# A change to a kernel

A Trainium2 kernel in raw Bass. Each change is traced through the code before it is run; then its result is given, and at the end why.

## The inputs

From the reference program:

~~~python
kernel_name = 'mk_xattn_ffn_d2_seqx_r8_52d185'
~~~

The reference program's inputs, by name, type and shape:

~~~text
x: float32 [4, 256, 256]
ctx_512: float32 [4, 256, 64]
mask_SxS2_bk1: bool [256, 256]
mask_BxS2_bf0: bool [4, 256]
L0_xattn_Wq: float32 [2048, 256]
L0_xattn_w_kc_q: float32 [16, 128, 192]
L0_xattn_w_kc_kv: float32 [16, 128, 64]
L0_xattn_W_qr: float32 [16, 192, 64]
L0_xattn_W_kr: float32 [16, 64, 64]
L0_xattn_Wo: float32 [256, 2048]
L0_ffn_w_fc: float32 [1024, 256]
L0_ffn_w_proj: float32 [256, 1024]
L1_xattn_Wq: float32 [64, 64]
L1_xattn_bq: float32 [64]
L1_xattn_Wk: float32 [64, 64]
L1_xattn_bk: float32 [64]
L1_ffn_w_router: float32 [256]
L1_ffn_b_router: float32 []
L1_ffn_norm1_w: float32 [256]
L1_ffn_wv: float32 [256, 256]
L1_ffn_bv: float32 [256]
L1_ffn_wo: float32 [256, 256]
L1_ffn_norm2_w: float32 [256]
L1_ffn_w_gate: float32 [256, 704]
L1_ffn_w_up: float32 [256, 704]
L1_ffn_w_down: float32 [704, 256]
~~~

## The kernel

This version passes the check below. Parts that the changes do not touch are left out, as marked.

~~~python
from contextlib import ExitStack
import concourse.bass as bass
from concourse import mybir
ALU = mybir.AluOpType
ACT = mybir.ActivationFunctionType
AX = mybir.AxisListType.X
F32 = mybir.dt.float32
F32R = mybir.dt.float32r
BF16 = mybir.dt.bfloat16
U16 = mybir.dt.uint16
U8 = mybir.dt.uint8
ABSMAX = bass.bass_isa.ReduceOp.absmax
P = 128
B, S, D = 4, 256, 256
TOK = B * S
NT = TOK // P
DK = D // P
H, K, DC, DCQ, R = 16, 128, 64, 192, 64
PAIRS = H // 2
RT = 2 * DCQ // P
CH = 512
FF0 = 4 * D
FT0 = FF0 // P
FF1 = 704
FT1 = -(-FF1 // P)
# ... lines 26 to 66 stand in the diff
W8_PIECES = 2 * DK * FF0 // PIECE
C_WQ = 0
# ... lines 69 to 75 left out
A_ID = 0
# ... lines 77 to 79 left out
B_CQ = 0
# ... lines 81 to 84 left out
def build(nc, x, ctx_t, ctx_n, blob, const_a, const_b, wq1_t, wk1_t, attn_mask, key_mask,
          w_fc_t, w_proj_t, small, w_router, wv_t, wo, w_gate, w_up, w_down, out):
    with ExitStack() as ctx:
        def sb(name, shape, dt=F32):
            return ctx.enter_context(nc.sbuf_tensor(name, shape, dt))
# ... lines 90 to 96 left out
        ktmp = sb("ktmp", [P, TOK])
        weights_only = ctx.enter_context(ExitStack())
# ... lines 99 to 105 stand in the diff
        wfc8 = sb("wfc8", [P, DK, FF0], BF16)
        wpr8 = sb("wpr8", [P, FT0, D], BF16)
# ... lines 108 to 125 left out
        pad = sb("pad", [P, P])[:]
        ones = sb("ones", [P, P])[:]
        wcol = sb("wcol", [P, 1])
        wdiag = sb("wdiag", [P, 2])
        ws = sb("ws", [P, 2])
        wsi = sb("wsi", [P, 2])
        wsi20 = sb("wsi20", [P, 2])
# ... lines 133 to 138 left out
        wd = sb("wd", [P, FT1, D])
        wd_high = sb("wd_high", [P, FT1, D], F32R)
        wd_rest = sb("wd_rest", [P, FT1, D], F32R)
        with ExitStack() as loop_only:
            def part(name, shape, dt=F32R):
# ... lines 144 to 150 stand in the diff
            w1 = [[part(f"w1_{j}_{i}", [P, DK, 2 * DCQ]) for i in range(2)] for j in range(2)]
            wqk = [part(f"wqk_{j}", [P, 2 * P], F32) for j in range(2)]
            uT = [part(f"uT_{j}", [P, CH], F32) for j in range(2)]
# ... lines 154 to 159 stand in the diff
        tail_all = sb("tail_all", [P, 2 * 2 * RT * CH])
        qk1 = sb("qk1", [P, NT, S])
        mbias = sb("mbias", [P, NT, S])
# ... lines 163 to 184 left out
        wst = xn[:].rearrange("p t d -> p (t d)")
        wst2 = ctxT[:].rearrange("p a t -> p (a t)")
# ... lines 187 to 192 left out
        hm = [bf_m[:, 0, :], bf_m[:, 1, :], prob[0][:].rearrange("p a s -> p (a s)").bitcast(BF16)]
        wg = blobs[:, 0:DK * FF1].rearrange("p (a b) -> p a b", a=DK)
        wu = blobs[:, DK * FF1:2 * DK * FF1].rearrange("p (a b) -> p a b", a=DK)
        wvo = cb[:, 0:DK * D].rearrange("p (a b) -> p a b", a=DK)
# ... lines 197 to 206 stand in the diff
        d_id, d_first, shift_ready = sem("d_id"), sem("d_first"), sem("shift_ready")
        ones_ready = sem("ones_ready")
        d_blob = [sem(f"d_blob{i}") for i in range(NBLOB)]
        d_wqk1, d_fc, d_pr, d_ffn1, d_wvo, d_out = (sem(n) for n in
# ... lines 211 to 216 left out
        turned_copied = sem("turned_copied")
        qk_ready, qk_copied = sem("qk_ready"), sem("qk_copied")
        kv_turned, kv_ready, kva_ready = (sem(n) for n in ("kv_turned", "kv_ready", "kva_ready"))
        prep_ready, w1_high, w1_parts = sem("prep_ready"), sem("w1_high"), sem("w1_parts")
        wqk_ready = sem("wqk_ready")
        wkvo_ready = sem("wkvo_ready")
        turned_high = sem("turned_high")
        rot_ready, joined = sem("rot_ready"), sem("joined")
        ctx1_here, q_ready = sem("ctx1_here"), sem("q_ready")
        u_ready, u_copied = sem("u_ready"), sem("u_copied")
        scores_ready, max_ready, probs_ready = sem("scores_ready"), sem("max_ready"), sem("probs_ready")
        probsT_ready, probsT_copied = sem("probsT_ready"), sem("probsT_copied")
        sum_turned, normed, pv_ready, cT_copied = sem("sum_turned"), sem("normed"), sem("pv_ready"), sem("cT_copied")
        attn_ready, x1_ready = sem("attn_ready"), sem("x1_ready")
        wmax_ready, wmax_turned, wdiag_ready = sem("wmax_ready"), sem("wmax_turned"), sem("wdiag_ready")
        wmax_here, wscale_ready, wcast_ready, w8_ready = (sem(n) for n in
# ... lines 233 to 256 left out
        wd_rounded, wd_low, down_taken = sem("wd_rounded"), sem("wd_low"), sem("down_taken")
        ident = ca[:, A_ID:A_ID + P]
        cosq = cb[:, B_CQ:B_CQ + RT * S].rearrange("p (r s) -> p r s", r=RT)
# ... lines 260 to 262 left out
        def w1_parts_of(w, i, folded):
            heads = folded[:, 0:2 * DCQ].rearrange("p (h u n) -> p h u n", h=2, u=2)
            shared = w[:, i, 2 * P:3 * P].rearrange("p (u h n) -> p h u n", u=2, h=2)
            return ((w[:, i, 0:2 * P].rearrange("p (h u n) -> p h u n", h=2, u=2), heads[:, :, :, 0:DC]),
                    (shared, heads[:, :, :, DC:HALF]))
        def w8_piece(j):
            half, lo = j // (W8_PIECES // 2), j % (W8_PIECES // 2) * PIECE
            dst = (wfc8, wpr8)[half][:].rearrange("p a b -> p (a b)")
# ... lines 271 to 277 stand in the diff
            return h_rows[:, t, :]
        def atbuf(t):
# ... lines 280 to 300 left out
        wd_parts = ((slice(0, P), slice(0, WD_CUT[0])), (slice(0, P), slice(WD_CUT[0], WD_CUT[1])),
# ... lines 302 to 304 left out
        def _(sp):
# ... lines 306 to 314 left out
            sp.dma_start(wb[1], blob[1]).then_inc(d_blob[1], 16)
            sp.dma_start(sm[:], small).then_inc(d_small, 16)
            sp.wait_ge(turned, 4)
            sp.dma_start(wst.rearrange("p (k f) -> p k f", k=DK),
                         w_fc_t.rearrange("(k p) f -> p k f", p=P)).then_inc(d_fc, 16)
            sp.wait_ge(kv_ready, 1)
            sp.dma_start(wst2.rearrange("p (k f) -> p k f", k=FT0),
                         w_proj_t.rearrange("(k p) f -> p k f", p=P)).then_inc(d_pr, 16)
            for f in range(NBLOB, PAIRS):
                sp.wait_ge(prep_ready, PREPS * (f - NBLOB + 1))
                sp.dma_start(wb[f % NBLOB], blob[f]).then_inc(d_blob[f % NBLOB], 16)
                if f == NBLOB:
                    blocks = FF1 // P
                    sp.dma_start(wd[:, 0:blocks, :],
                                 w_down[0:blocks * P, :].rearrange("(k p) f -> p k f", p=P)).then_inc(d_ffn1, 16)
                    sp.dma_start(wd[0:FF1 - blocks * P, blocks, :], w_down[blocks * P:FF1, :]).then_inc(d_ffn1, 16)
# ... lines 331 to 337 stand in the diff
            sp.dma_start(mA[:], attn_mask.rearrange("(a p) s -> p a s", p=P)).then_inc(d_mask, 16)
            sp.dma_start(mK[:].rearrange("p b s -> p (b s)"),
                         key_mask.rearrange("(o b) s -> o (b s)", o=1).to_broadcast([P, TOK])).then_inc(d_mask, 16)
            sp.dma_start(wvs[:], wv_t.rearrange("(k p) f -> p k f", p=P)).then_inc(d_wvo, 16)
            sp.dma_start(wos[:], wo.rearrange("(k p) f -> p k f", p=P)).then_inc(d_wvo, 16)
            sp.dma_start(wr[:], w_router.rearrange("(o d) -> o d", o=1).to_broadcast([P, D])).then_inc(d_router, 16)
            out_v = out.rearrange("(t p) d -> p t d", p=P)
            for t in range(NT):
                sp.wait_ge(y_ready, t + 1)
                sp.dma_start(out_v[:, t, :], qk1[:, t, :]).then_inc(d_out, 16)
            sp.wait_ge(d_out, 16 * NT)
        @block.gpsimd
        def _(pool):
            steps = [0]
            def in_order(ins):
                steps[0] += 1
                ins.then_inc(pool_step, 1)
                pool.wait_ge(pool_step, steps[0])
# ... lines 356 to 363 left out
            def join(n, r):
                pool.wait_ge(rot_ready, RT * n + r + 1)
                low, up, rz = rots(n)
                if r == 2:
                    pool.tensor_tensor(rz[:, 0, :], rz[:, 0, :], rz[:, 1, :], ALU.add).then_inc(joined, 1)
                else:
                    pool.tensor_tensor(low[:, r, :], low[:, r, :], up[:, r, :], ALU.add).then_inc(joined, 1)
            def norm_probs(n):
                pool.wait_ge(sum_turned, n + 1)
                p = prob[n % PROBS]
                pool.tensor_tensor(p[:], p[:], rinv[:, n % PROBS, :].unsqueeze(2).to_broadcast([P, 2, S]),
                                   ALU.mult).then_inc(normed, 1)
# ... lines 376 to 392 left out
            pool.tensor_tensor(kv_rows, kv_rows, kt.rearrange("p b a d -> p (b a) d"), ALU.add).then_inc(kva_ready, 1)
            join(0, 0)
            join(0, 1)
            join(0, 2)
# ... lines 397 to 408 stand in the diff
                in_order(pool.memset(bvb[:, k, :], 1.0))
                ins = pool.tensor_scalar(bvb[:, k, :], bvb[:, k, :], sm[:, M_BV + k:M_BV + k + 1], None, ALU.mult)
# ... lines 411 to 462 left out
        def _(act):
# ... lines 464 to 467 left out
            def fold_copy(f, i):
                pW = fold_bank(f, i)
                act.wait_ge(prep_ready, PREPS * f + i + 1)
                if i < 2:
                    for to, src in w1_parts_of(w1[f % 2][0], i, pW):
                        ins = act.copy(to, src)
                    ins.then_inc(w1_high, 1)
                elif i == 2:
                    act.copy(wqk[f % 2][:], pW[:, 0:2 * P]).then_inc(wqk_ready, 1)
                else:
                    act.copy(wkvo[:, f, :], pW[:, 0:D]).then_inc(wkvo_ready, 1)
# ... lines 479 to 482 left out
            for t in range(4, NT):
                act.activation(xn[:, t, :], xs[:, t, :], ACT.Identity, bias=negmean[:, t:t + 1],
                               scale=rstd[:, t:t + 1]).then_inc(norm_ready, 1)
            fold_copy(0, 2)
            turned_copy(2, xnT[0], turned_high, (2, 3))
# ... lines 488 to 494 stand in the diff
            for i in range(2):
                act.wait_ge(kv_turned, i + 1)
                act.copy(ktmp[:, i * CH:(i + 1) * CH], bank[i][:]).then_inc(kv_ready, 1)
            fold_copy(1, 1)
# ... lines 499 to 549 stand in the diff
                else:
                    act.wait_ge(v_first, 1)
                act.activation(steps_x[:, t, :], xn[:, t, :], ACT.Abs, scale=2.0 ** 20).then_inc(m_ready, 1)
            def round_gate(i):
                act.wait_ge(d_gate, 32)
                w, cols = wgu_parts[i]
                act.copy(wgu_high[:, :, cols], w).then_inc(wgu_rounded, 1)
            def qk_copy(b):
                act.wait_ge(qk_ready, 4 + b + 1)
                act.activation(qk1[:, 2 * b:2 * b + 2, :].rearrange("p a s -> p (a s)"), bank[QK_BANK[b]][:], ACT.Copy,
                               scale=float(HK1) ** -0.5).then_inc(qk_copied, 1)
            def x8T_copies(c):
                act.wait_ge(x8T_ready, c + 1)
                for k in range(DK):
                    act.copy(x8T[:, k, c * CH:(c + 1) * CH],
                             bank[4 + 2 * c + k][:].bitcast(BF16)[:, 0:CH]).then_inc(x8T_copied, 1)
# ... lines 566 to 574 left out
            for i in range(2):
                for c in range(2):
                    n = 2 * i + c
                    act.wait_ge(qk_ready, n + 1)
                    act.activation(proj1[:, i, c * CH:(c + 1) * CH], bank[4 + n][0:HK1, :], ACT.Identity,
                                   bias=sm[0:HK1, M_BQ + i:M_BQ + i + 1]).then_inc(qk_copied, 1)
# ... lines 581 to 691 left out
        def _(dve):
            steps = [0]
            def in_order(ins):
                steps[0] += 1
                ins.then_inc(dve_step, 1)
                dve.wait_ge(dve_step, steps[0])
# ... lines 698 to 713 left out
            def w1_low(f, i):
                dve.wait_ge(w1_high, 2 * f + i + 1)
                for (to, src), (high, _) in zip(w1_parts_of(w1[f % 2][1], i, fold_bank(f, i)),
                                                w1_parts_of(w1[f % 2][0], i, fold_bank(f, i))):
                    ins = dve.tensor_tensor(to, src, high.bitcast(F32), ALU.subtract)
                ins.then_inc(w1_parts, 1)
            def turned_low(i):
                dst = (i % 2, slice((i // 2) * CH, (i // 2 + 1) * CH))
                dve.wait_ge(turned_high, i + 1)
                dve.tensor_tensor(xnT[1][:, dst[0], dst[1]], bank[4 + i][:], xnT[0][:, dst[0], dst[1]].bitcast(F32),
                                  ALU.subtract).then_inc(turned_copied, 1)
            def tokens(ap):
# ... lines 726 to 734 stand in the diff
                    dve.wait_ge(u_ready, 2 * (n - 2) + 1)
                if r < 2 and n:
# ... lines 737 to 748 stand in the diff
                    ins = dve.bn_stats(stats[:, t, :], xs[:, t, :])
# ... lines 750 to 773 left out
            dve.tensor_copy(ident16[:], ident).then_inc(ident16_ready, 1)
            def x1_tiles(i):
                t = 2 * i
                dve.wait_ge(attn_ready, i + 1)
                dve.tensor_tensor(xs[:, t:t + 2, :].rearrange("p t d -> p (t d)"), bank[OUT_BANK[i]][:],
                                  xs[:, t:t + 2, :].rearrange("p t d -> p (t d)"), ALU.add).then_inc(x1_ready, 1)
                dve.wait_ge(x1_ready, i + 1)
                for a in range(2):
                    dve.bn_stats(stats[:, t + a, :], xs[:, t + a, :])
                dve.tensor_reduce(spread[:, 0, t:t + 2], xs[:, t:t + 2, :], AX, ALU.max)
                return dve.tensor_reduce(spread[:, 1, t:t + 2], xs[:, t:t + 2, :], AX, ALU.min)
            def wd_part(i):
                p, k = wd_parts[i]
# ... lines 787 to 842 stand in the diff
            dve.wait_ge(attn_ready, B)
            dve.tensor_tensor(xs[:, NT - 2:NT, :].rearrange("p t d -> p (t d)"), bank[OUT_BANK[B - 1]][:],
                              xs[:, NT - 2:NT, :].rearrange("p t d -> p (t d)"), ALU.add).then_inc(x1_ready, 1)
            dve.wait_ge(x1_ready, B)
# ... lines 847 to 1119 left out
        def _(pe):
# ... lines 1121 to 1132 left out
            def prep(f, i):
                if f == 0 and i == 0:
                    pe.wait_ge(d_first, 16)
# ... lines 1136 to 1149 stand in the diff
                        ins = pe.matmul(o[:, h, :, :], w_view(f, C_WQ, D)[:, h, i * P:(i + 1) * P],
                                        w_view(f, C_KCQ, DCQ)[:, h, :].rearrange("p (u n) -> p u n", u=2),
                                        start=True, stop=True)
                elif i == 2:
                    blob_f = wb[f % NBLOB]
                    for r, (lo, hi) in enumerate(((0, DC), (DC, P), (0, P))):
                        at = 0 if r < 2 else P
                        ins = pe.matmul(pW[:, at + lo:at + hi], blob_f[:, C_QR + r * P:C_QR + (r + 1) * P],
                                        blob_f[:, C_KR + lo:C_KR + hi], start=True, stop=True)
                else:
                    for h in range(2):
                        ins = pe.matmul(pW[h * DC:(h + 1) * DC, 0:D], w_view(f, C_KCKV, DC)[:, h, :],
                                        w_view(f, C_WO, D)[:, h, :], start=True, stop=True)
                ins.then_inc(prep_ready, 1)
            def turn_keys():
                pe.wait_ge(kva_ready, 1)
                pe.wait_ge(rot_ready, 2)
# ... lines 1167 to 1172 left out
            def latent_q(m):
                f, c, r = m // QSTEPS, m % QSTEPS // RT, m % RT
                if m % QSTEPS == 0:
# ... lines 1176 to 1183 stand in the diff
                    ins = product(q_bank(m)[:], [w[:, k, r * P:(r + 1) * P] for w in w1[f % 2]],
                                  [w[:, k, c * CH:(c + 1) * CH] for w in xnT], k == 0, k == DK - 1)
                ins.then_inc(q_ready, 1)
            def latent_u(n, shared):
                f = n // 2
                low, _, rz = rots(n)
                pe.wait_ge(joined, RT * n + 2 + shared)
                if shared:
                    pe.matmul(pu[:], wqk[f % 2][:, P:2 * P], rz[:, 0, :], start=False, stop=True).then_inc(u_ready, 1)
                    return
# ... lines 1194 to 1258 stand in the diff
            pe.wait_ge(ones_ready, 1)
            for _ in range(WARM):
                pe.matmul(bank[7][:, 0:P], ones, ones, start=True, stop=True)
            prep(0, 0)
# ... lines 1263 to 1272 left out
            for m in range(RT, QSTEPS):
                latent_q(m)
            turn_keys()
            prep(1, 1)
            latent_u(0, 0)
# ... lines 1278 to 1320 stand in the diff
                for _ in range(n):
                    pe.matmul(bank[spare][:], ident16[:], wfc8[:, 0, 0:CH], start=True, stop=True)
            def turn_largest(n):
                pe.wait_ge(pad_ready, n)
                pe.transpose(bank[n - 1][:, 0:P], pad, ident).then_inc(turned_max, 1)
            def largest_everywhere(n, w):
                pe.wait_ge(cast_ready, n)
                pe.matmul(bank[n + 1][:, 0:w], ones, cast[:, 0:w], start=True, stop=True).then_inc(everywhere, 1)
# ... lines 1329 to 1555 left out
~~~

## The check

Each version is built for the chip and then run in the instruction-level simulator with its race detector on. The run must end, and the outputs must be finite and agree with the reference within bounds. A version can fail by a data race, a semaphore race, a deadlock, NaN or inf, wrong values, a read of memory that it has not written, or a refusal by the build. The simulator fills memory that was never written with NaN and refuses most reads of bytes that still belong to an earlier tile.

## Change 1, to the kernel above

~~~diff
--- before.py
+++ after.py
@@ -26,41 +26,31 @@
 HK1 = 64
 FP8_MAX = 448.0
 MASKED = -1.5e38
-NUNIT = 2 * B
-SLOTS = 12
 OUT_BANK = (0, 7, 2, 1)
-AHEAD = 4
 PREPS = 4
 WARM = 24
-PROBS = 3
+UNITS = 4
+PROBS = UNITS
+SCORE_BANK = (1, 3, 5, 6)
 QK_BANK = (0, 2, 4, 5)
 GATE_PAIR = (0, 1, 3, 2, 0, 1, 1, 0, 1, 0, 1, 0)
 GATED_FIRST = (0, 0, 0, 0, 1, 2, 6, 5, 7, 8, 9, 10)
 WD_CUT = (3, FT1 - 1, FT1)
-WD_STEPS = (0, 4, 8)
-ROUND_AT = 5 * SLOTS + 2
+WD_ROUNDS = (8, 9, 10)
 DOWN_BANK = (4, 5, 0, 1, 4, 5, 6, 7)
 QSTEPS = 2 * RT
 ALLQ = PAIRS * QSTEPS
 GROUPS = 2 * PAIRS
-STEP = SLOTS // 2
-UNIT_AT = {0: 0, 1: 1, 3: 2, 4: 3}
-TURN_AFTER = 3
-CONTEXT_AT = 17
-LAST = STEP * (GROUPS - 1) + CONTEXT_AT + 3
-LAST_PAIR = SLOTS * PAIRS
-PREP_AT = (1, 5, 7, 11)
-SCALE_AT = LAST_PAIR - SLOTS + 3
-CAST_AT = LAST_PAIR - 1
-def unit_at(s):
-    n, k = s // STEP - 2, UNIT_AT.get(s % STEP)
-    return 4 * n + k if k is not None and 0 <= n < GROUPS else None
-def batch_at(s):
-    n, late = divmod(s - CONTEXT_AT, STEP // 2)
-    return n if late == 0 and 0 <= n < B * PAIRS else None
-def last_pair_at(s):
-    n, late = divmod(s - LAST_PAIR - 7, STEP // 2)
-    return n if late == 0 and 0 <= n < B else None
+SCALE_ROUND = GROUPS - 4
+QUIET = GROUPS - 2
+def folds_at(g):
+    p = g // 2 + 2
+    if p >= PAIRS:
+        return (None, None)
+    return ((p, 0), (p, 1)) if g % 2 == 0 else ((p, 2), None)
+def late_fold_at(g):
+    p = g // 2 + 1
+    return p if g % 2 == 0 and 2 <= p < PAIRS else None
 HALF = DCQ // 2
 Q_BANK = (0, 1, 3, 4, 5, 6)
 PIECE = 512
@@ -99,7 +89,7 @@
         blobs = weights_only.enter_context(nc.sbuf_tensor("blobs", [P, NBLOB * BLOB], F32, side="right"))
         wb = [blobs[:, i * BLOB:(i + 1) * BLOB] for i in range(NBLOB)]
         prob = [sb("prob_0", [P, 2, S])]
-        negmax = sb("negmax", [P, 2, 2])
+        negmax = sb("negmax", [P, UNITS, 2])
         rsum = sb("rsum", [P, PROBS, 2])
         rinv = sb("rinv", [P, PROBS, 2])
         sm = sb("sm", [P, CM])
@@ -144,7 +134,7 @@
                 return loop_only.enter_context(nc.sbuf_tensor(name, shape, dt))
             cT = part("cT", [P, PAIRS, TOK], F32)
             wkvo = part("wkvo", [P, PAIRS, D], F32)
-            prob += [part(f"prob_{i}", [P, 2, S], F32) for i in range(1, PROBS)]
+            prob += [part(f"prob_{i}", [P, 2, S], F32) for i in range(1, PROBS - 1)]
             probT = [part(f"probT_{i}", [P, 2, S], F32) for i in range(2)]
             kva = part("kva", [P, NT, DC], F32)
             xnT = [part(f"xnT{i}", [P, DK, TOK]) for i in range(2)]
@@ -154,6 +144,8 @@
             rot_low = [part(f"rot_low{j}", [P, 2, CH], F32) for j in range(2)]
             rot_up = part("rot_up", [P, 2, CH], F32)
             rot_z = [part(f"rot_z{j}", [P, 2, CH], F32) for j in range(2)]
+            prob += [part(f"prob_{PROBS - 1}", [P, 2, S], F32)]
+            probT += [part(f"probT_{i}", [P, 2, S], F32) for i in range(2, UNITS)]
         ctxn = prob[PROBS - 1][:].rearrange("p a s -> p (a s)").rearrange("p (t d) -> p t d", t=NT)
         wgu_high = sb("wgu_high", [P, DK, 2 * FF1], F32R)
         wgu_rest = sb("wgu_rest", [P, DK, 2 * FF1], F32R)
@@ -197,10 +189,12 @@
         bvo = cb[:, DK * D:(DK + 1) * D]
         bvb = cb[:, (DK + 1) * D:(DK + 1) * D + DK * P].rearrange("p (a b) -> p a b", a=DK)
         bank = [ctx.enter_context(nc.psum_tensor(f"bank{i}", [P, 512], F32)) for i in range(8)]
-        pq, pu, pT, pW = bank[0], bank[2], bank[4], bank[7]
-        pS, pV = [bank[1], bank[3]], [bank[5], bank[6]]
+        pq, pu, pT = [bank[0], bank[7]], bank[2], bank[4]
+        pS, pV, last_pV = [bank[i] for i in SCORE_BANK], bank[4], [bank[5], bank[6]]
         def fold_bank(f, i):
-            return bank[i] if f == 0 and i < 3 else pW
+            if f < 2:
+                return bank[i] if f == 0 and i < 3 else bank[7]
+            return pu if i < 3 else pq[0]
         d_x, d_ca, d_cb, d_ctx, d_small, d_mask = (sem(n) for n in
                                                     ("d_x", "d_ca", "d_cb", "d_ctx", "d_small", "d_mask"))
         d_router, d_x2 = sem("d_router"), sem("d_x2")
@@ -271,7 +265,7 @@
             return half, (wst, wst2)[half][:, lo:lo + PIECE], dst[:, lo:lo + PIECE], \
                 bf_m[:].rearrange("p a t -> p (a t)")[:, j % 4 * PIECE:(j % 4 + 1) * PIECE]
         def q_bank(m):
-            return bank[Q_BANK[m]] if m < QSTEPS else pq
+            return bank[Q_BANK[m]] if m < QSTEPS else pq[m % 2]
         def rots(n):
             return rot_low[n % 2][:], rot_up[:], rot_z[n % 2][:]
         def hbuf(t):
@@ -331,7 +325,7 @@
             sp.wait_ge(prep_ready, PREPS * PAIRS)
             sp.dma_start(wg, w_gate.rearrange("(k p) f -> p k f", p=P)).then_inc(d_gate, 16)
             sp.dma_start(wu, w_up.rearrange("(k p) f -> p k f", p=P)).then_inc(d_gate, 16)
-            sp.wait_ge(scores_ready, NUNIT * PAIRS)
+            sp.wait_ge(scores_ready, UNITS * GROUPS)
             sp.dma_start(ctx1[:], ctx_t).then_inc(ctx1_here, 16)
             sp.dma_start(wqk1[:, 0, :], wq1_t).then_inc(d_wqk1, 16)
             sp.dma_start(wqk1[:, 1, :], wk1_t).then_inc(d_wqk1, 16)
@@ -397,12 +391,17 @@
             join(1, 0)
             join(1, 1)
             join(1, 2)
-            for s in range(SLOTS, LAST + 1):
-                m = s // 2
-                if unit_at(s - 1) is not None:
-                    norm_probs(unit_at(s - 1))
-                if s % 2 == 1 and m < ALLQ:
-                    join(m // RT, m % RT)
+            for g in range(GROUPS):
+                n = g + 2
+                norm_probs(UNITS * g)
+                norm_probs(UNITS * g + 1)
+                if n < GROUPS:
+                    join(n, 0)
+                norm_probs(UNITS * g + 2)
+                norm_probs(UNITS * g + 3)
+                if n < GROUPS:
+                    join(n, 1)
+                    join(n, 2)
             pool.wait_ge(d_small, 16)
             pool.wait_ge(rot_ready, ALLQ)
             for k in range(DK):
@@ -488,7 +487,7 @@
             def u_copy(n):
                 act.wait_ge(u_ready, 2 * (n + 1))
                 if n >= 2:
-                    act.wait_ge(scores_ready, NUNIT // 2 * (n - 1))
+                    act.wait_ge(scores_ready, UNITS * (n - 1))
                 act.copy(uT[n % 2][:], pu[:]).then_inc(u_copied, 1)
             fold_copy(0, 3)
             fold_copy(1, 0)
@@ -499,51 +498,91 @@
             u_copy(0)
             fold_copy(1, 2)
             fold_copy(1, 3)
-            for s in range(SLOTS, LAST + 1):
-                m, f, slot = s // 2, s // SLOTS, s % SLOTS
-                if slot == 0 and 2 <= f < PAIRS:
-                    fold_copy(f, 3)
-                if slot == PREP_AT[1] + 1 and f + 1 < PAIRS:
-                    fold_copy(f + 1, 1)
-                n = unit_at(s - TURN_AFTER - 1)
-                if n is not None:
-                    act.wait_ge(probsT_ready, n + 1)
-                    if n >= 2:
-                        act.wait_ge(pv_ready, n // 2)
-                    act.copy(probT[n % 2][:].rearrange("p a s -> p (a s)"), pT[:]).then_inc(probsT_copied, 1)
-                n = unit_at(s)
-                if n is not None:
-                    act.wait_ge(max_ready, n + 1)
-                    if n >= PROBS:
-                        act.wait_ge(probsT_ready, n - PROBS + 1)
-                    elif n == PROBS - 1:
-                        act.wait_ge(kva_ready, 1)
-                    for st in range(2):
-                        ins = act.activation(prob[n % PROBS][:, st, :], pS[n % 2][:, st * S:(st + 1) * S], ACT.Exp,
-                                             bias=negmax[:, n % 2, st:st + 1],
-                                             accum_out=rsum[:, n % PROBS, st:st + 1])
-                    ins.then_inc(probs_ready, 1)
-                if s % 2 == 1 and m % RT == 1 and m // RT - 1 < GROUPS:
-                    u_copy(m // RT - 1)
-                if slot - 1 in (PREP_AT[0], PREP_AT[2]) and f + 1 < PAIRS:
-                    fold_copy(f + 1, PREP_AT.index(slot - 1))
-                n = batch_at(s)
-                if n is not None:
-                    g, b = n // B, n % B
-                    act.wait_ge(pv_ready, n + 1)
-                    act.copy(cT[:, g, b * S:(b + 1) * S], pV[b % 2][:, 0:S]).then_inc(cT_copied, 1)
-                if s - ROUND_AT in WD_STEPS:
-                    act.wait_ge(d_ffn1, 32)
-                    p, k = wd_parts[WD_STEPS.index(s - ROUND_AT)]
-                    act.copy(wd_high[p, k, :], wd[p, k, :]).then_inc(wd_rounded, 1)
-                if 0 <= s - CAST_AT < W8_PIECES:
-                    j = s - CAST_AT
-                    half, src, _, step = w8_piece(j)
-                    act.wait_ge(wscale_ready, 1)
-                    if j >= 4:
-                        act.wait_ge(w8_ready, j - 3)
-                    act.activation(step, src, ACT.Abs, scale=wsi20[:, half:half + 1])
-                    act.activation(src, src, ACT.Copy, scale=wsi[:, half:half + 1]).then_inc(wcast_ready, 1)
+            def exponentials(n):
+                act.wait_ge(max_ready, n + 1)
+                if n >= PROBS:
+                    act.wait_ge(probsT_ready, n - PROBS + 1)
+                elif n == PROBS - 1:
+                    act.wait_ge(kva_ready, 1)
+                for st in range(2):
+                    ins = act.activation(prob[n % PROBS][:, st, :], pS[n % UNITS][:, st * S:(st + 1) * S], ACT.Exp,
+                                         bias=negmax[:, n % UNITS, st:st + 1],
+                                         accum_out=rsum[:, n % PROBS, st:st + 1])
+                ins.then_inc(probs_ready, 1)
+            def turned_probs(n):
+                act.wait_ge(probsT_ready, n + 1)
+                if n >= UNITS:
+                    act.wait_ge(pv_ready, n // UNITS)
+                act.copy(probT[n % UNITS][:].rearrange("p a s -> p (a s)"), pT[:]).then_inc(probsT_copied, 1)
+            def context_copy(g):
+                act.wait_ge(pv_ready, g + 1)
+                act.copy(cT[:, g // 2, g % 2 * CH:(g % 2 + 1) * CH], pV[:]).then_inc(cT_copied, 1)
+            def last_context_copy(a):
+                act.wait_ge(pv_ready, GROUPS + a)
+                at = CH + a * S
+                act.copy(cT[:, PAIRS - 1, at:at + S], last_pV[a][:, 0:S]).then_inc(cT_copied, 1)
+            def wd_round(i):
+                act.wait_ge(d_ffn1, 32)
+                p, k = wd_parts[i]
+                act.copy(wd_high[p, k, :], wd[p, k, :]).then_inc(wd_rounded, 1)
+            def w8_cast(j):
+                half, src, _, step = w8_piece(j)
+                act.wait_ge(wscale_ready, 1)
+                if j >= 4:
+                    act.wait_ge(w8_ready, j - 3)
+                act.activation(step, src, ACT.Abs, scale=wsi20[:, half:half + 1])
+                act.activation(src, src, ACT.Copy, scale=wsi[:, half:half + 1]).then_inc(wcast_ready, 1)
+            for g in range(QUIET):
+                n = UNITS * g
+                if late_fold_at(g) is not None:
+                    fold_copy(late_fold_at(g), 3)
+                if g:
+                    context_copy(g - 1)
+                exponentials(n)
+                exponentials(n + 1)
+                exponentials(n + 2)
+                u_copy(g + 1)
+                turned_probs(n)
+                exponentials(n + 3)
+                first, second = folds_at(g)
+                if first is not None:
+                    fold_copy(*first)
+                turned_probs(n + 1)
+                turned_probs(n + 2)
+                if second is not None:
+                    fold_copy(*second)
+                turned_probs(n + 3)
+                if g in WD_ROUNDS:
+                    wd_round(WD_ROUNDS.index(g))
+            n = UNITS * QUIET
+            context_copy(QUIET - 1)
+            exponentials(n)
+            exponentials(n + 1)
+            w8_cast(0)
+            exponentials(n + 2)
+            u_copy(QUIET + 1)
+            turned_probs(n)
+            exponentials(n + 3)
+            w8_cast(1)
+            turned_probs(n + 1)
+            w8_cast(2)
+            turned_probs(n + 2)
+            w8_cast(3)
+            turned_probs(n + 3)
+            for j in range(4, W8_PIECES):
+                w8_cast(j)
+            n = UNITS * (QUIET + 1)
+            context_copy(QUIET)
+            exponentials(n)
+            exponentials(n + 1)
+            exponentials(n + 2)
+            turned_probs(n)
+            exponentials(n + 3)
+            turned_probs(n + 1)
+            turned_probs(n + 2)
+            turned_probs(n + 3)
+            last_context_copy(0)
+            last_context_copy(1)
             def step_size(t):
                 if t:
                     act.wait_ge(v_ready, t)
@@ -726,9 +765,12 @@
                 return ap.rearrange("p (b s) -> p b s", b=2)
             def angles(tab, r, lo=0, hi=P):
                 return tab[lo:hi, r, :].unsqueeze(1).to_broadcast([hi - lo, 2, S])
-            def rope(m):
+            def rope_parts(m):
                 n, r = m // RT, m % RT
                 low, up, rz = rots(n)
+                return (low[:, r, :], up[:, r, :]) if r < 2 else (rz[:, 0, :], rz[:, 1, :])
+            def rope_straight(m):
+                n, r = m // RT, m % RT
                 dve.wait_ge(q_ready, m + 1)
                 src = q_bank(m)
                 if r == 0 and n >= 2:
@@ -737,12 +779,16 @@
                     dve.wait_ge(joined, RT * (n - 1) + r + 1)
                 if r == 2 and n >= 2:
                     dve.wait_ge(u_ready, 2 * (n - 1))
-                straight, crossed = (low[:, r, :], up[:, r, :]) if r < 2 else (rz[:, 0, :], rz[:, 1, :])
-                dve.tensor_tensor(tokens(straight), tokens(src[:]), angles(cosq, r), ALU.mult)
+                dve.tensor_tensor(tokens(rope_parts(m)[0]), tokens(src[:]), angles(cosq, r), ALU.mult)
+            def rope_crossed(m):
+                r, src, crossed = m % RT, q_bank(m), rope_parts(m)[1]
                 for lo, to in ((0, DC), (DC, 0)):
                     ins = dve.tensor_tensor(tokens(crossed[to:to + DC, :]), tokens(src[lo:lo + DC, :]),
                                             angles(sinq, r, lo, lo + DC), ALU.mult)
                 ins.then_inc(rot_ready, 1)
+            def rope(m):
+                rope_straight(m)
+                rope_crossed(m)
             for i in range(2):
                 dve.wait_ge((d_x, d_x2)[i], 16)
                 for t in range(4 * i, 4 * i + 4):
@@ -787,56 +833,84 @@
                 dve.wait_ge(wd_rounded, i + 1)
                 dve.tensor_tensor(wd_rest[p, k, :], wd[p, k, :], wd_high[p, k, :].bitcast(F32),
                                   ALU.subtract).then_inc(wd_low, 1)
-            for s in range(SLOTS, LAST + 1):
-                m, f, slot = s // 2, s // SLOTS, s % SLOTS
-                if unit_at(s) is not None and unit_at(s) % 2 == 0:
-                    for n in (unit_at(s), unit_at(s) + 1):
-                        dve.wait_ge(scores_ready, n + 1)
-                        if n >= 2:
-                            dve.wait_ge(probs_ready, n - 1)
-                        dve.tensor_reduce(negmax[:, n % 2, :], pS[n % 2][:].rearrange("p (a s) -> p a s", a=2), AX,
-                                          ALU.max, negate=True).then_inc(max_ready, 1)
-                n = unit_at(s - 1)
-                if n is not None:
-                    dve.wait_ge(probs_ready, n + 1)
-                    dve.reciprocal(rinv[:, n % PROBS, :], rsum[:, n % PROBS, :]).then_inc(sum_turned, 1)
-                if f + 1 < PAIRS and slot == PREP_AT[1] + 1:
-                    w1_low(f + 1, 1)
-                if s % 2 == 0 and m < ALLQ:
-                    rope(m)
-                if f + 1 < PAIRS and slot == PREP_AT[0] + 2:
-                    w1_low(f + 1, 0)
-                if f == 1 and slot == 9:
-                    dve.wait_ge(d_fc, 16)
+            def largest_score(n):
+                dve.wait_ge(scores_ready, n + 1)
+                if n >= UNITS:
+                    dve.wait_ge(probs_ready, n - UNITS + 1)
+                dve.tensor_reduce(negmax[:, n % UNITS, :], pS[n % UNITS][:].rearrange("p (a s) -> p a s", a=2), AX,
+                                  ALU.max, negate=True).then_inc(max_ready, 1)
+            def inverse_sum(n):
+                dve.wait_ge(probs_ready, n + 1)
+                dve.reciprocal(rinv[:, n % PROBS, :], rsum[:, n % PROBS, :]).then_inc(sum_turned, 1)
+            def weight_largest(i):
+                dve.wait_ge((d_fc, d_pr)[i], 16)
+                if i == 0:
                     dve.wait_ge(kva_ready, 1)
-                    dve.tensor_reduce(pad[:, 0:1], wst, AX, ALU.max, apply_absolute_value=True)\
-                        .then_inc(wmax_ready, 1)
-                if f == 2 and slot == 3:
-                    dve.wait_ge(d_pr, 16)
-                    dve.tensor_reduce(pad[:, 1:2], wst2, AX, ALU.max, apply_absolute_value=True)\
-                        .then_inc(wmax_ready, 1)
-                if s == SCALE_AT + 1:
+                dve.tensor_reduce(pad[:, i:i + 1], (wst, wst2)[i], AX, ALU.max, apply_absolute_value=True)\
+                    .then_inc(wmax_ready, 1)
+            def w8_round(j):
+                _, src, dst, step = w8_piece(j)
+                dve.wait_ge(wcast_ready, j + 1)
+                in_order(dve.scalar_tensor_tensor(out=src, in0=step, scalar=1.5 * 2.0 ** 14, in1=src,
+                                                  op0=ALU.max, op1=ALU.subtract))
+                dve.scalar_tensor_tensor(out=dst, in0=step, scalar=1.5 * 2.0 ** 14, in1=src,
+                                         op0=ALU.max, op1=ALU.subtract).then_inc(w8_ready, 1)
+            for g in range(QUIET):
+                n, m = UNITS * g, RT * (g + 2)
+                first, second = folds_at(g)
+                largest_score(n)
+                largest_score(n + 1)
+                largest_score(n + 2)
+                inverse_sum(n)
+                rope_straight(m)
+                inverse_sum(n + 1)
+                rope_crossed(m)
+                largest_score(n + 3)
+                inverse_sum(n + 2)
+                rope_straight(m + 1)
+                inverse_sum(n + 3)
+                rope_crossed(m + 1)
+                if first is not None and first[1] < 2:
+                    w1_low(*first)
+                if g == SCALE_ROUND:
                     dve.wait_ge(wmax_turned, 1)
-                    in_order(dve.tensor_reduce(wcol[:], pW[:, 0:P], AX, ALU.max))
+                    in_order(dve.tensor_reduce(wcol[:], pu[:, 0:P], AX, ALU.max))
                     dve.tensor_scalar(wdiag[:], ident[:, 0:2], wcol[:], None, ALU.mult).then_inc(wdiag_ready, 1)
-                if s == SCALE_AT + 4:
+                rope(m + 2)
+                if second is not None:
+                    w1_low(*second)
+                if g in (1, 2):
+                    weight_largest(g - 1)
+                if g in WD_ROUNDS:
+                    wd_part(WD_ROUNDS.index(g))
+                if g == SCALE_ROUND:
                     dve.wait_ge(wmax_here, 1)
-                    in_order(dve.tensor_scalar(ws[:], pW[:, P:P + 2], 1.0 / FP8_MAX, 1e-6, ALU.mult, ALU.max))
+                    in_order(dve.tensor_scalar(ws[:], pu[:, P:P + 2], 1.0 / FP8_MAX, 1e-6, ALU.mult, ALU.max))
                     in_order(dve.reciprocal(wsi[:], ws[:]))
                     dve.tensor_scalar(wsi20[:], wsi[:], 2.0 ** 20, None, ALU.mult).then_inc(wscale_ready, 1)
-                if 0 <= s - CAST_AT - 1 < W8_PIECES:
-                    j = s - CAST_AT - 1
-                    _, src, dst, step = w8_piece(j)
-                    dve.wait_ge(wcast_ready, j + 1)
-                    in_order(dve.scalar_tensor_tensor(out=src, in0=step, scalar=1.5 * 2.0 ** 14, in1=src,
-                                                      op0=ALU.max, op1=ALU.subtract))
-                    dve.scalar_tensor_tensor(out=dst, in0=step, scalar=1.5 * 2.0 ** 14, in1=src,
-                                             op0=ALU.max, op1=ALU.subtract).then_inc(w8_ready, 1)
-                if s - ROUND_AT - 1 in WD_STEPS:
-                    wd_part(WD_STEPS.index(s - ROUND_AT - 1))
-                i = last_pair_at(s - 2)
-                if i is not None:
-                    ins = x1_tiles(i)
+            n = UNITS * QUIET
+            largest_score(n)
+            largest_score(n + 1)
+            largest_score(n + 2)
+            inverse_sum(n)
+            largest_score(n + 3)
+            inverse_sum(n + 1)
+            w8_round(0)
+            inverse_sum(n + 2)
+            inverse_sum(n + 3)
+            for j in range(1, W8_PIECES):
+                w8_round(j)
+            n = UNITS * (QUIET + 1)
+            largest_score(n)
+            largest_score(n + 1)
+            largest_score(n + 2)
+            inverse_sum(n)
+            largest_score(n + 3)
+            inverse_sum(n + 1)
+            inverse_sum(n + 2)
+            inverse_sum(n + 3)
+            x1_tiles(0)
+            x1_tiles(1)
             in_order(x1_tiles(B - 2))
             for t in range(NT - 2):
                 dve.bn_aggr(mv[:, t, :], stats[:, t, :])
@@ -1136,14 +1210,25 @@
                 elif i == 0 or f == 0 and i == 2:
                     pe.wait_ge(d_blob[f % NBLOB], 16 * (f // NBLOB + 1))
                 pW = fold_bank(f, i)
-                if i == 0 and f:
-                    pe.wait_ge(wkvo_ready, f)
-                elif i in (1, 2) and f:
-                    pe.wait_ge(w1_parts, 2 * f + i)
-                elif i == 3 and f:
+                if f == 0:
+                    if i == 3:
+                        pe.wait_ge(turned_copied, 4)
+                elif i == 0:
+                    if f == 1:
+                        pe.wait_ge(wkvo_ready, 1)
+                    else:
+                        pe.wait_ge(u_copied, 2 * f - 2)
+                elif i == 1:
+                    pe.wait_ge(w1_parts, 2 * f + 1)
+                elif i == 2:
+                    if f == 1:
+                        pe.wait_ge(w1_parts, 2 * f + 2)
+                    else:
+                        pe.wait_ge(u_copied, 2 * f - 1)
+                elif f == 1:
                     pe.wait_ge(wqk_ready, f + 1)
-                elif i == 3:
-                    pe.wait_ge(turned_copied, 4)
+                else:
+                    pe.wait_ge(rot_ready, RT * (2 * f - 2) + 5)
                 if i < 2:
                     o = pW[:, 0:2 * DCQ].rearrange("p (h u n) -> p h u n", h=2, u=2)
                     for h in range(2):
@@ -1176,8 +1261,12 @@
                     pe.wait_ge(w1_parts, 2 * f + 2)
                 if m in (0, RT):
                     pe.wait_ge(turned_copied, 2 * c + 2)
-                if m > QSTEPS:
-                    pe.wait_ge(rot_ready, m)
+                if m > QSTEPS + 1:
+                    pe.wait_ge(rot_ready, m - 1)
+                    if m % RT == 0 and late_fold_at(m // RT - 2) is not None:
+                        pe.wait_ge(wkvo_ready, late_fold_at(m // RT - 2) + 1)
+                elif m == QSTEPS + 1:
+                    pe.wait_ge(wkvo_ready, 2)
                 elif m == QSTEPS:
                     pe.wait_ge(kv_ready, 1)
                 for k in range(DK):
@@ -1194,65 +1283,81 @@
                 pe.wait_ge(wqk_ready, f + 1)
                 if n:
                     pe.wait_ge(u_copied, n)
+                if 2 <= n < GROUPS - 2:
+                    if n % 2:
+                        pe.wait_ge(wqk_ready, n // 2 + 2)
+                    else:
+                        pe.wait_ge(w1_parts, n + 4)
+                elif n == GROUPS - 2:
+                    pe.wait_ge(wscale_ready, 1)
                 for h in range(2):
                     ins = pe.matmul(pu[h * DC:(h + 1) * DC, :], wqk[f % 2][:, h * DC:(h + 1) * DC], low[:, h, :],
                                     start=True, stop=False)
                 ins.then_inc(u_ready, 1)
-            def scores(n):
-                g, b = n // NUNIT, n % NUNIT // 2
-                pe.wait_ge(u_copied, 2 * g + b // 2 + 1)
-                if n:
-                    pe.wait_ge(probs_ready, n)
+            def scores(g, a):
+                b = (2 * g + a) % B
+                pe.wait_ge(u_copied, g + 1)
+                if g:
+                    pe.wait_ge(probs_ready, UNITS * (g - 1) + 2 * a + 2)
                 else:
-                    pe.wait_ge(rot_ready, 4)
+                    pe.wait_ge(rot_ready, QSTEPS)
                 for st in range(2):
-                    at = (b % 2) * S + st * P
+                    at = a * S + st * P
                     for h in range(2):
                         lo, hi = h * DC, (h + 1) * DC
-                        ins = pe.matmul(pS[h][:, st * S:(st + 1) * S], uT[b // 2][lo:hi, at:at + P],
+                        ins = pe.matmul(pS[2 * a + h][:, st * S:(st + 1) * S], uT[g % 2][lo:hi, at:at + P],
                                         ktmp[lo:hi, b * S:(b + 1) * S], start=True, stop=True)
                         if st == 1:
                             ins.then_inc(scores_ready, 1)
             def turn_probs(n):
+                g = n // UNITS
                 pe.wait_ge(normed, n + 1)
                 if n:
                     pe.wait_ge(probsT_copied, n)
                 else:
                     pe.wait_ge(rot_ready, QSTEPS)
+                if n % UNITS == 0 and g:
+                    pe.wait_ge(cT_copied, g)
                 for lt in range(2):
                     for st in range(2):
                         ins = pe.transpose(pT[:, lt * S + st * P:lt * S + (st + 1) * P],
                                            prob[n % PROBS][:, st, lt * P:(lt + 1) * P], ident)
                 ins.then_inc(probsT_ready, 1)
-            def context(n):
-                b = n % B
-                pe.wait_ge(probsT_copied, 2 * n + 2)
-                if n >= 2:
-                    pe.wait_ge(cT_copied, n - 1)
+            def context_of(g, a, o):
+                b = (2 * g + a) % B
                 for lt in range(2):
                     for h in range(2):
-                        ins = pe.matmul(pV[b % 2][h * DC:(h + 1) * DC, 0:S], kva[:, 2 * b + lt, :], probT[h][:, lt, :],
+                        ins = pe.matmul(o[h * DC:(h + 1) * DC, :], kva[:, 2 * b + lt, :], probT[2 * a + h][:, lt, :],
                                         start=(lt == 0), stop=(lt == 1))
-                ins.then_inc(pv_ready, 1)
+                return ins
+            def contexts(g):
+                if g == 0:
+                    pe.wait_ge(kva_ready, 1)
+                pe.wait_ge(probsT_copied, UNITS * (g + 1))
+                context_of(g, 0, pV[:, 0:S])
+                context_of(g, 1, pV[:, S:2 * S]).then_inc(pv_ready, 1)
+            def last_contexts():
+                pe.wait_ge(probs_ready, UNITS * GROUPS)
+                for a in range(2):
+                    pe.wait_ge(probsT_copied, UNITS * (GROUPS - 1) + 2 * a + 2)
+                    context_of(GROUPS - 1, a, last_pV[a][:, 0:S]).then_inc(pv_ready, 1)
             def project(t, f):
                 return pe.matmul(bank[OUT_BANK[t // 2]][:, t % 2 * D:(t % 2 + 1) * D], cT[:, f, t * P:(t + 1) * P],
                                  wkvo[:, f, :], start=(f == 0 and t % 2 == 0), stop=(f == PAIRS - 1 and t % 2 == 1))
             def project_ahead(n):
                 t, f = n // (PAIRS - 1), n % (PAIRS - 1)
                 if f == 0:
-                    pe.wait_ge(cT_copied, B * (PAIRS - 1) + t // 2 + 1 - B)
+                    pe.wait_ge(cT_copied, 2 * (PAIRS - 1) - 1 + t // B)
                 if n == 0:
                     pe.wait_ge(rot_ready, ALLQ)
                     pe.wait_ge(wkvo_ready, PAIRS)
-                if f == 0 and t == 2:
-                    pe.wait_ge(wscale_ready, 1)
                 if f == 0 and t == 4:
                     pe.wait_ge(u_copied, GROUPS)
                 if f == 0 and t == 6:
-                    pe.wait_ge(probs_ready, NUNIT * PAIRS - 1)
+                    pe.wait_ge(probs_ready, UNITS * (GROUPS - 1) + 1)
                 project(t, f)
             def project_last(i):
-                pe.wait_ge(cT_copied, B * (PAIRS - 1) + i + 1)
+                pe.wait_ge(cT_copied, 2 * PAIRS - 1 + max(i - 1, 0))
                 for t in (2 * i, 2 * i + 1):
                     ins = project(t, PAIRS - 1)
                 ins.then_inc(attn_ready, 1)
@@ -1278,43 +1383,70 @@
             latent_u(0, 1)
             prep(1, 2)
             prep(1, 3)
-            for s in range(SLOTS, LAST + 1):
-                m, f, slot = s // 2, s // SLOTS, s % SLOTS
-                if unit_at(s) is not None and unit_at(s) % 2 == 0:
-                    if unit_at(s) == 0:
-                        pe.wait_ge(kv_ready, 2)
-                    scores(unit_at(s))
-                if s % 2 == 0 and m < ALLQ:
-                    latent_q(m)
-                if s % 2 == 1 and m // RT - 1 < GROUPS:
-                    n = m // RT - 1
-                    if m % RT < 2:
-                        latent_u(n, m % RT)
-                if slot in PREP_AT and f + 1 < PAIRS:
-                    prep(f + 1, PREP_AT.index(slot))
-                if s == SCALE_AT:
+            def small_tiles(g):
+                if g + 1 < GROUPS:
+                    latent_u(g + 1, 0)
+                if late_fold_at(g) is not None:
+                    prep(late_fold_at(g), 3)
+                if g:
+                    contexts(g - 1)
+                if g == 0:
+                    pe.wait_ge(kv_ready, 2)
+                scores(g, 0)
+                scores(g, 1)
+            def ahead(lo, hi):
+                for n in range(lo, hi):
+                    project_ahead(n)
+            for g in range(QUIET):
+                n, m = UNITS * g, RT * (g + 2)
+                first, second = folds_at(g)
+                small_tiles(g)
+                latent_q(m)
+                latent_u(g + 1, 1)
+                latent_q(m + 1)
+                turn_probs(n)
+                if first is not None:
+                    prep(*first)
+                if g == SCALE_ROUND:
                     pe.wait_ge(wmax_ready, 2)
-                    pe.wait_ge(wkvo_ready, PAIRS)
-                    pe.transpose(pW[:, 0:P], pad, ident).then_inc(wmax_turned, 1)
-                if s == SCALE_AT + 3:
+                    pe.wait_ge(u_copied, g + 2)
+                    pe.transpose(pu[:, 0:P], pad, ident).then_inc(wmax_turned, 1)
+                turn_probs(n + 1)
+                latent_q(m + 2)
+                turn_probs(n + 2)
+                if second is not None:
+                    prep(*second)
+                if g == SCALE_ROUND:
                     pe.wait_ge(wdiag_ready, 1)
-                    pe.matmul(pW[:, P:P + 2], ones, wdiag[:], start=True, stop=True).then_inc(wmax_here, 1)
-                if s >= LAST_PAIR:
-                    for n in range(AHEAD * (s - LAST_PAIR), AHEAD * (s - LAST_PAIR + 1)):
-                        if n < 6 * (PAIRS - 1):
-                            project_ahead(n)
-                if s > LAST - AHEAD:
-                    for n in range(AHEAD * (s - LAST + AHEAD - 1), AHEAD * (s - LAST + AHEAD)):
-                        if n < 2 * (PAIRS - 1):
-                            project_ahead(6 * (PAIRS - 1) + n)
-                if last_pair_at(s) is not None:
-                    project_last(last_pair_at(s))
-                if batch_at(s) is not None:
-                    if batch_at(s) == 0:
-                        pe.wait_ge(kva_ready, 1)
-                    context(batch_at(s))
-                if unit_at(s - TURN_AFTER) is not None:
-                    turn_probs(unit_at(s - TURN_AFTER))
+                    pe.matmul(pu[:, P:P + 2], ones, wdiag[:], start=True, stop=True).then_inc(wmax_here, 1)
+                turn_probs(n + 3)
+            n = UNITS * QUIET
+            small_tiles(QUIET)
+            latent_u(QUIET + 1, 1)
+            ahead(0, 4)
+            turn_probs(n)
+            ahead(4, 8)
+            turn_probs(n + 1)
+            ahead(8, 12)
+            turn_probs(n + 2)
+            ahead(12, 16)
+            turn_probs(n + 3)
+            ahead(16, 34)
+            n = UNITS * (QUIET + 1)
+            small_tiles(QUIET + 1)
+            ahead(34, 42)
+            turn_probs(n)
+            ahead(42, 44)
+            turn_probs(n + 1)
+            project_last(0)
+            turn_probs(n + 2)
+            ahead(44, 46)
+            turn_probs(n + 3)
+            project_last(1)
+            last_contexts()
+            ahead(46, 50)
+            project_last(2)
+            ahead(50, NT * (PAIRS - 1))
             project_last(B - 1)
             pe.wait_ge(x1_ready, B)
             def keep_busy(n, spare):
~~~

### Trace

1. Hunks in order.
- Constants: slot tables give way to UNITS=4, PROBS=4, SCORE_BANK, SCALE_ROUND=12, QUIET=14, `folds_at` and `late_fold_at`.
- Buffers: `negmax` grows; `prob` has 4 tiles and `probT` 4; the last `prob` tile and `probT[2:4]` are allocated after `rot_z`. `ctxn` moves to `prob[3]`.
- Banks: pq=0,7; pu=2; pT and pV both 4; pS=1,3,5,6; last_pV=5,6. Folds with f>=2 use bank 2 (i<3) or bank 0 (i=3).
- SP: `scores_ready` count is 4*16=64, formerly 8*8=64.
- Pool, Act, DVE and PE: the step loops become rounds g. `rope` is split. `cT_copied` and `pv_ready` now count groups.

2. Space and layout. The loop part grows by 2048 (one `prob`) plus 4096 (two `probT`) bytes per partition. The new tiles come after every older loop tile, so `cT` through `rot_z` keep their offsets relative to each other. Later tail tensors reuse this region. Those that might reach 106496 bytes into it, where `prob_3` starts, are in lines 163 to 184, left out. The total cannot be formed.

3. Does `ctxn` die before `prob[3]` is written? Unit 3 is the first writer: `elif n == PROBS - 1: act.wait_ge(kva_ready, 1)`. That is the guard the old tile had, now at index 3.

4. Bank 2, shared by latent u and folds. Does each new writer wait for the last reader?
- Round 0: u(1), then `prep(2,0)` waits `u_copied` 2*2-2=2, which is u(0) and u(1). `prep(2,1)` waits `w1_parts` 5, so w1_low(2,0) is done.
- Round 1: latent_u(2,0) waits `w1_parts` 2+4=6, so w1_low(2,1) is done. `prep(2,2)` waits `u_copied` 3.
- Round 2: latent_u(3,0) waits `wqk_ready` 3//2+2=3, the copy of (2,2).
- Round 12: n=13 waits `wqk_ready` 8, fold (7,2). The pad transpose waits `u_copied` 14. The second matmul waits `wdiag_ready`, after DVE has read the first.
- Round 13: n=14 waits `wscale_ready`.
Between latent_u(n,0) and its `start=False` half, PE writes only banks 0, 7, 4 and pS, so no start clears the partial sum.

5. Banks 0 and 7. latent_q(6) waits `kv_ready` 1, covering Act's read of bank 0. latent_q(7) on bank 7 waits `wkvo_ready` 2, after fold (1,3). From m=8, `rot_ready` m-1 means the rope of m-2, the same bank, is finished. `prep(2,3)` in round 2 waits `rot_ready` 3*2+5=11, so m=10, the last even m, is done. latent_q(12) then waits `wkvo_ready` 3. For p=7, round 12, the count is 41, so m=40 is done, which is the even one among 39 to 41.

6. Bank 4 serves both pT and pV. contexts(g-1) waits `probsT_copied` 4g, so every transpose of round g-1 has been copied out. turn_probs(4g) waits `cT_copied` g, so the context copy is out. In `contexts` the second batch's start clears bits of the first, but the first batch's sums are complete; the Trainium skill on PSUM says such a start clears bits and not data. The two heads write different quadrants.

7. Scores. scores(g,a) waits `probs_ready` 4(g-1)+2a+2, so both exponentials of those banks are done, and each follows its maximum. For g=0, `rot_ready` 6 frees the first q banks and `kv_ready` 2 frees bank 1. The two heads use different row strips but different banks. `u_copy(n)` waits `scores_ready` 4(n-1), after scores(n-2), the last reader of `uT[n%2]`.

8. Recycled small tiles. exp(n) waits `probsT_ready` n-3; turn_probs(n-4) itself waited for `normed` n-3, which follows `sum_turned`. That chain protects `prob`, `rsum` and `rinv`. `negmax` waits `probs_ready` n-3. `probT[n%4]` waits `pv_ready` n//4, the contexts of the previous round: for n=60 that is 15, contexts(14).

9. Weights. fold_copy(2,0) overwrites `w1[0]` after `prep(2,0)`, which PE issues after latent_q(7); the skill's TensorE page says matmuls complete in program order, so m=0 to 5 have been read. (2,2) overwrites `wqk[0]` in round 1, after latent_u(1,1) in round 0. For f=3 the same holds at rounds 2 and 3.

10. Deadlock in a middle round, g=4, n=16, m=18. PE's u, contexts and scores depend on round 3. Act does exp 16, 17, 18, needing the three maxima DVE issues first. DVE's inverse(16) follows exp 16, and straight(18) needs latent_q(18), gated by `rot_ready` 17. Pool norms 16, so PE turns 16; Act copies it and does exp 19. DVE's inverse(19) then passes. `prep(4,0)` needs `u_copied` 6, which Act raised before turned(16). w1_low(4,0) lets `prep(4,1)` go, placed after turn 18; turn 18 needs norm 18, behind join(6,0), which needs `rot_ready` 19 from crossed(18), earlier on DVE. No cycle appears.

11. Round 12: DVE waits `wmax_turned` after rope 43, and PE has transposed by then; `wmax_here` is waited after rope(44), while PE issues that matmul before turn(51). Round 14: w8_round(0) needs w8_cast(0), which Act places after exp 57. w8_cast(4) waits `w8_ready` 1. DVE does inverse 58 and 59 before w8_round(1), so turned(59) is reachable. Closed.

12. Is the final counting consistent? `pv_ready` and `cT_copied` reach 15 from groups 0 to 14, then 17. last_context_copy waits 16 and 17. project_last waits 15, 15, 16, 17. project_ahead waits 13 for t<4 (group 12) and 14 for t>=4 (group 13), raised by context_copy(13) at the start of round 14. Bank 0 and 7 wait `rot_ready` 48; bank 2 waits `u_copied` 16; bank 1 waits `probs_ready` 61, which covers unit 60. last_contexts waits `probs_ready` 64 for banks 5 and 6. Ranges 0..34, 34..42, 42..44, 44..46, 46..50 and 50..56 cover all 56.

13. Could the tail overwrite `cT` early? `wgu_high` may reuse its bytes, and ahead(50,56), t=7 with f=1 to 6, now comes after project_last(2). Where Act calls `round_gate`, and what it has waited for, is left out. Nothing printed shows it running before `x1_ready` 4.

14. Weighing: the printed banks, counts and buffers close, and no cycle was found. The riskiest new access is folds sharing bank 2 with u, closed by `pe.wait_ge(w1_parts, n + 4)` and its neighbours. The remaining doubt is the tail's reuse of loop memory and the unseen space total. The version is expected to pass.

Verdict before the run: it passes the check (chance of passing: 75 in 100).

### Result

The version passed the check. It also gave the right result on a Trainium2 chip.

## Why change 1 passed

A near version failed with a data race:

~~~text
PsumBankConflict: PSUM bank conflict (core 0): Activation READ(bank4) and the earlier PE WRITE(bank4) both use PSUM bank 4, partitions 0-31, and nothing orders them: the earlier instruction is PE instruction #163 and engine Activation is only synchronized with PE instructions through #162.
Prior Instruction I-2806 :  PE Matmult wait:S[probsT_copied]>=2 out=[dt.float32@bank4_set:[[512, 64], [1, 256]]] in=[dt.float32@probT_0_set:[[512, 128], [1, 256]], dt.float32@kva_set:[[512, 128], [1, 64]]] start_tensor_calc=True stop_tensor_calc=False tile_size=(128, 64) tile_position=(0, 0) 
[cut]
~~~

From that version to this one (the hunks that bear on the fault; 7 others are left out):

~~~diff
--- before.py
+++ after.py
@@ -1327,5 +1326,4 @@
             def context_of(g, a, o):
                 b = (2 * g + a) % B
-                pe.wait_ge(probsT_copied, UNITS * g + 2 * a + 2)
                 for lt in range(2):
                     for h in range(2):
@@ -1336,4 +1334,5 @@
                 if g == 0:
                     pe.wait_ge(kva_ready, 1)
+                pe.wait_ge(probsT_copied, UNITS * (g + 1))
                 context_of(g, 0, pV[:, 0:S])
                 context_of(g, 1, pV[:, S:2 * S]).then_inc(pv_ready, 1)
@@ -1341,4 +1340,5 @@
                 pe.wait_ge(probs_ready, UNITS * GROUPS)
                 for a in range(2):
+                    pe.wait_ge(probsT_copied, UNITS * (GROUPS - 1) + 2 * a + 2)
                     context_of(GROUPS - 1, a, last_pV[a][:, 0:S]).then_inc(pv_ready, 1)
             def project(t, f):
~~~

Bank 4 now has two roles: `pT` and `pV` are both `bank[4]`, which holds the turned probabilities and the context sums in turn. Before the change contexts wrote `[bank[5], bank[6]]`, apart from `pT`.

The easiest break is a context matmul that starts once its own operands are ready, while Activation still copies a later unit out of the same bank. The line that prevents it is `pe.wait_ge(probsT_copied, UNITS * (g + 1))`, placed in `contexts` before the first matmul.

The near version waited inside `context_of` for `UNITS * g + 2 * a + 2`, which is 2 for group 0, batch 0. The reported matmul carries exactly `wait:S[probsT_copied]>=2`, reads `probT_0` and writes bank 4. PE had already waited for 3 copies in `turn_probs(3)`, so the unordered Activation read is likely the copy of unit 3; the message does not name it. With the wait at 4, all four copies precede the write.

In the other direction, `pe.wait_ge(cT_copied, g)` holds the next transposes until the context is copied out. The Trainium skill's PSUM page states the rule: two engines may not access one bank and quadrant at once, so the guard goes by bank and quadrant, not by address. The final contexts may wait for fewer copies because they write banks 5 and 6.

The trace in hindsight. The forecast was right. Step 6 decided it: `probsT_copied` 4g before the contexts and `cT_copied` g before the next transposes are the two orders bank 4 needs between its two roles, and the first is the one the near version lacked. Step 14 ranked the folds in bank 2 as riskiest, while the near run broke in bank 4. Steps 2 and 13 rested on left-out lines, the space total and the tail's reuse of loop memory; the build, the simulator pass and the right chip result leave no failure there in these runs.

To carry over. When a change puts a matmul output into a PSUM bank that another engine still copies from, check that the writer waits for every outstanding copy from that bank, not only for the copies that supply its operands.
